# A change to a kernel

A Trainium2 kernel in raw Bass. Each change is traced through the code before it is run; then its result is given, and at the end why.

## The inputs

From the reference program:

~~~python
kernel_name = 'mk_gnn_preln_d2_gnn_r8_38e143'
~~~

The reference program's inputs, by name, type and shape:

~~~text
x: float32 [6250, 256]
src: int32 [100000]
dst: int32 [100000]
edge_attr_64: float32 [100000, 64]
edge_type_8: int32 [100000]
L0_gnn_G: float32 [256, 64]
L0_gnn_Wi: float32 [256, 256]
L0_gnn_bi: float32 [256]
L0_gnn_Wj: float32 [256, 256]
L0_gnn_bj: float32 [256]
L0_gnn_res_w1: float32 [3, 256, 256]
L0_gnn_res_b1: float32 [3, 256]
L0_gnn_res_w2: float32 [3, 256, 256]
L0_gnn_res_b2: float32 [3, 256]
L0_gnn_Wv: float32 [256, 256]
L0_gnn_bv: float32 [256]
L1_gnn_W_rel: float32 [3, 8, 256, 256]
L1_gnn_W_root: float32 [3, 256, 256]
L1_gnn_bias: float32 [3, 256]
~~~

## The kernel

This version passes the check below. Parts that the changes do not touch are left out, as marked.

~~~python
from contextlib import ExitStack
import concourse.bass as bass
from concourse import mybir
P = 128
N, E, D, RBF, REL, LAYERS, RES = 6250, 100000, 256, 64, 8, 3, 3
NT = -(-N // P)
NPAD = NT * P
TAILROWS = N - (NT - 1) * P
COLS = E // P // 4 * 4
REST = E - COLS * P
KC = COLS + 4
PIECE = 20
# ... lines 13 to 18 left out
SC, SW = 7 * P, 8 * P
# ... lines 20 to 26 left out
def wait(eng, sem, value):
    if not isinstance(value, int):
        eng.wait_ge(sem, value)
        if eng.engine in (mybir.EngineType.Activation, mybir.EngineType.DVE, mybir.EngineType.Pool):
            eng.nop(nofuse=True)
    elif value > 0:
        eng.wait_ge(sem, value)
class Sort:
# ... lines 35 to 38 left out
    def switch(self, pe, done):
        p, nc = self.p, self.p.nc
        pe.wait_ge(self.segment, done)
        for m in range(7):
            last = nc.tensor.transpose(p.wide[:, m * P:(m + 1) * P], p.Z[:, m * P:(m + 1) * P], p.ident[:, :])
# ... lines 44 to 51 left out
    def substep(self, dve, seg, i):
# ... lines 53 to 63 left out
            d = 1 << (n - 1 - i)
            if k < 7:
                a, o = (b[:, 0:SC].rearrange("p (g up h two d) -> p g up h two d", up=2, two=2, d=d, h=(1 << k) // (2 * d))
                        for b in (self.cur, out))
                self.exchange(a[:, :, 0, :, 0, :], a[:, :, 0, :, 1, :], o[:, :, 0, :, 0, :], o[:, :, 0, :, 1, :])
                last = self.exchange(a[:, :, 1, :, 0, :], a[:, :, 1, :, 1, :], o[:, :, 1, :, 1, :], o[:, :, 1, :, 0, :])
            else:
                a, o = cut(self.cur, SC, d), cut(out, SC, d)
                last = self.exchange(a[:, :, 0, :], a[:, :, 1, :], o[:, :, 0, :], o[:, :, 1, :])
        elif seg % 2 and i == 0:
            k = 8 + (seg - 1) // 2
            d = 1 << (k - 8)
            cols = SW if k > 14 else SC
            a, o, e = cut(p.wide, cols, d), cut(out, cols, d), p.E[:, 0:cols // 2].rearrange("p (g d) -> p g d", d=d)
            if k < 17:
                nc.vector.tensor_scalar(e[:, 0::2, :], a[:, 0::2, 1, :], -1.0, None, ALU.mult)
                self.stepped(dve, nc.vector.tensor_scalar(e[:, 1::2, :], a[:, 1::2, 0, :], -1.0, None, ALU.mult))
                wait(dve, self.step, self.steps)
                self.exchange(a[:, 0::2, 0, :], e[:, 0::2, :], o[:, 0::2, 0, :], o[:, 0::2, 1, :])
                last = self.exchange(a[:, 1::2, 1, :], e[:, 1::2, :], o[:, 1::2, 0, :], o[:, 1::2, 1, :])
            else:
                self.stepped(dve, nc.vector.tensor_scalar(e, a[:, :, 0, :], -1.0, None, ALU.mult))
                wait(dve, self.step, self.steps)
                last = self.exchange(a[:, :, 1, :], e, o[:, :, 0, :], o[:, :, 1, :])
        elif i == 0:
            d = P // 2
            a, o, e = cut(p.wide, SC, d), cut(out, SC, d), p.E[:, 0:SC // 2].rearrange("p (g d) -> p g d", d=d)
            self.stepped(dve, nc.vector.tensor_copy(e, a[:, :, 1, :]))
            wait(dve, self.step, self.steps)
            last = self.exchange(a[:, :, 0, :], e, o[:, :, 0, :], o[:, :, 1, :])
        else:
            d = (1 << (8 + (seg - 1) // 2 - 8 - i)) if seg % 2 else (P // 2 >> i)
            cols = SW if seg % 2 and 2 * d > P else SC
            a, o = cut(self.cur, cols, d), cut(out, cols, d)
            last = self.exchange(a[:, :, 0, :], a[:, :, 1, :], o[:, :, 0, :], o[:, :, 1, :])
        if out is p.Z:
            last.then_inc(self.segment, 1)
        else:
            self.stepped(dve, last)
        self.cur = out
    def listed(self, dve, seg):
        dve.wait_ge(self.turned, seg)
        self.stepped(dve, self.p.nc.vector.tensor_copy(self.p.E[:, 0:SC], self.p.wide[:, 0:SC]))
        wait(dve, self.step, self.steps)
class Program:
    def __init__(self, nc, ctx, a):
        self.nc, self.ctx, self.a = nc, ctx, a
        f32, i32, u8 = mybir.dt.float32, mybir.dt.int32, mybir.dt.uint8
        self.f32, self.i32, self.u8 = f32, i32, u8
        def sb(name, shape, dt=f32):
            return ctx.enter_context(nc.sbuf_tensor(name, shape, dt))
        self.xj_table = nc.dram_tensor("xj_table", [NPAD, D], f32, kind="Internal").ap()
        self.edges = nc.dram_tensor("edges", [E + P, FW], f32, kind="Internal").ap()
        self.xr = [nc.dram_tensor(f"xr{i}", [NPAD * REL, D], f32, kind="Internal").ap() for i in range(2)]
        self.X = sb("X", [P, NT * D])
        self.V = sb("V", [P, (NT + 1) * D])
        self.WT = sb("WT", [P, 9 * 512])
        self.R0 = sb("R0", [P, 2 * REL * D])
        self.GT = sb("GT", [P, D])
        self.bias9 = sb("bias9", [P, D])
        self.bcol = sb("bcol", [P, LAYERS * 2])
        self.b1, self.b1neg, self.b2 = (sb(n, [P, 2 * RES]) for n in ("b1", "b1neg", "b2"))
        self.roots = sb("roots", [P, LAYERS * 512])
        self.rows = sb("rows", [P, NCH], i32)
        self.node = sb("node", [P, NCH])
        self.flag_s, self.flag_d = sb("flag_s", [1, HALVES], i32), sb("flag_d", [1, HALVES], i32)
        self.iota = sb("iota", [P, P])
        self.ident = sb("ident", [P, P])
        self.ones = sb("ones", [P, P])
        self.lane = sb("lane", [P, 1])
        self.sign = sb("sign", [P, 1])
        self.epsc = sb("epsc", [P, 1])
        self.cnt = sb("cnt", [P, NT])
        self.padi = sb("padi", [P, NT], i32)
        self.padf = sb("padf", [P, NT])
        self.padm = sb("padm", [P, NT], u8)
        self.padkey = [sb(f"padkey{i}", [P, NT], i32) for i in range(2)]
        self.arena = sb("arena", [P, ADDR])
        self.at = 0
        K = [self.part(SW) for _ in range(4)]
# ... lines 144 to 152 stand in the diff
        assert self.at <= ADDR, self.at
        return self.arena[:, self.at - n:self.at]
    def sem(self, name):
        return self.ctx.enter_context(self.nc.semaphore(name))
    def count_step(self, dve, g, key, eq, counted):
        ALU = mybir.AluOpType
        wait(dve, counted, g - 1)
        self.nc.vector.tensor_scalar(eq[g % 2], key, self.iota[:, g:g + 1], 0.0, ALU.is_equal, ALU.add,
                                     accum_out=self.cnt[:, g:g + 1]).then_inc(counted, 1)
    def pads(self, dve, totals, ready, steps, keys):
        nc, ALU = self.nc, mybir.AluOpType
        dve.wait_ge(ready, 1)
        nc.vector.tensor_scalar(self.padi[:, :], totals, float(P - 1), None, ALU.add).then_inc(steps, 1)
        wait(dve, steps, 1)
        nc.vector.tensor_scalar(self.padi[:, :], self.padi[:, :], 7, 7, ALU.logical_shift_right,
                                ALU.logical_shift_left).then_inc(steps, 1)
        wait(dve, steps, 2)
        nc.vector.tensor_scalar(self.padf[:, :], self.padi[:, :], float(P), None, ALU.max).then_inc(steps, 1)
        wait(dve, steps, 3)
        nc.vector.scalar_tensor_tensor(self.padm[:, :], self.padf[:, :], self.lane[:, 0:1], totals, ALU.subtract,
                                       ALU.is_gt).then_inc(steps, 1)
        wait(dve, steps, 4)
        nc.vector.copy_predicated(self.K0[:, KC:KC + NT], self.padm[:, :], keys.bitcast(self.f32)).then_inc(steps, 1)
        wait(dve, steps, 5)
        nc.vector.tensor_scalar(self.K0[:, 0:SC], self.K0[:, 0:SC], self.sign[:, 0:1], None, ALU.mult).then_inc(steps, 1)
        wait(dve, steps, 6)
    def tile_flags(self, dve, flag, steps, base):
        nc, ALU = self.nc, mybir.AluOpType
        t_i, t_f, ne = self.Z[0:1, 0:NCH + 1].bitcast(self.i32), self.K0[0:1, 0:NCH + 1], self.K1[0:1, 0:NCH]
        key = self.E[0:1, 0:NCH + 1].bitcast(self.i32)
        nc.vector.tensor_scalar(t_i, key, 24, 63, ALU.logical_shift_right, ALU.bitwise_and).then_inc(steps, 1)
        wait(dve, steps, base + 1)
        nc.vector.tensor_copy(t_f, t_i).then_inc(steps, 1)
        wait(dve, steps, base + 2)
        nc.vector.tensor_tensor(ne, t_f[:, 0:NCH], t_f[:, 1:NCH + 1], ALU.not_equal).then_inc(steps, 1)
        wait(dve, steps, base + 3)
        nc.vector.scalar_tensor_tensor(ne, t_f[:, 0:NCH], 1.0, ne, ALU.add, ALU.mult).then_inc(steps, 1)
        wait(dve, steps, base + 4)
        four = ne.rearrange("p (h c) -> p h c", c=4)
        two = t_f[:, 0:NCH // 2].rearrange("p (c h) -> p c h", c=2)
        for k in range(2):
            nc.vector.scalar_tensor_tensor(two[:, k, :], four[:, :, 2 * k + 1], 64.0, four[:, :, 2 * k], ALU.mult,
                                           ALU.add).then_inc(steps, 1)
        wait(dve, steps, base + 6)
        nc.vector.scalar_tensor_tensor(flag[:, :], two[:, 1, :], 4096.0, two[:, 0, :], ALU.mult, ALU.add).then_inc(steps, 1)
        wait(dve, steps, base + 7)
    def join_stats(self, dve, stats, mean, var, tmp, sem, base):
        nc, ALU = self.nc, mybir.AluOpType
        s6 = stats.rearrange("p (t c) -> p t c", c=6)
        nc.vector.tensor_tensor(tmp, s6[:, :, 1], s6[:, :, 4], ALU.subtract).then_inc(sem, 1)
        nc.vector.tensor_tensor(mean, s6[:, :, 1], s6[:, :, 4], ALU.add).then_inc(sem, 1)
        wait(dve, sem, base + 2)
        nc.vector.scalar_tensor_tensor(tmp, tmp, D / 4.0, tmp, ALU.mult, ALU.mult).then_inc(sem, 1)
        nc.vector.tensor_scalar(mean, mean, 0.5, None, ALU.mult).then_inc(sem, 1)
        nc.vector.tensor_tensor(var, s6[:, :, 2], s6[:, :, 5], ALU.add).then_inc(sem, 1)
        wait(dve, sem, base + 5)
        nc.vector.tensor_tensor(var, var, tmp, ALU.add).then_inc(sem, 1)
        wait(dve, sem, base + 6)
        nc.vector.tensor_scalar(var, var, 1.0 / D, None, ALU.mult).then_inc(sem, 1)
        wait(dve, sem, base + 7)
    def prepare(self):
        nc, a, f32, i32 = self.nc, self.a, self.f32, self.i32
        ALU, ACT = mybir.AluOpType, mybir.ActivationFunctionType
        ds, bank = bass.ds, self.bank
        X, V, WT, R0, bias9 = self.X, self.V, self.WT, self.R0, self.bias9
        sem = self.sem
        s_pad, s_c = sem("p_pad"), sem("p_consts")
        s_x, s_ix, s_w, s_b = sem("p_x"), sem("p_indices"), sem("p_weights"), sem("p_biases")
        s_wt, s_wc = sem("p_transposed"), sem("p_wt_copied")
        s_ip, s_st, s_agg, s_ln, s_exp, s_nw = (sem("p_index_prep"), sem("p_stats"), sem("p_aggr"), sem("p_lnvar"),
                                                sem("p_rstd0"), sem("p_newton"))
        s_cnt, s_tot, s_pads, s_flag = sem("p_counted"), sem("p_totals"), sem("p_pads"), sem("p_flags")
        s_h, s_e, s_l = sem("p_h"), sem("p_exp"), sem("p_log")
        s_xs, s_tr, s_xst, s_mm, s_out = (sem("p_xs"), sem("p_xs_transposed"), sem("p_xst"), sem("p_projected"),
                                          sem("p_outputs"))
        s_ab, s_e2, s_l2 = sem("p_abs"), sem("p_exp2"), sem("p_log2")
        s_xjo = sem("p_xj_rows")
        s_wr = [sem(f"p_xj_written{i}") for i in range(3)]
        s_fl = [sem(f"p_f_loaded{i}") for i in range(2)]
        s_ts = [sem(f"p_edges_written{i}") for i in range(2)]
        s_rp, s_zr, s_sg = sem("p_repacked"), sem("p_zero_rows"), sem("p_sign")
# ... lines 234 to 236 left out
        dst = self.roots[:, 0:KC].bitcast(i32)
# ... lines 238 to 241 left out
        eq = [V[:, 5120 + k * KC:5120 + k * KC + KC // 4].bitcast(self.u8) for k in range(2)]
# ... lines 243 to 254 left out
        raw = [V[:, m * 512:(m + 1) * 512] for m in range(9)]
        rawg = V[:, 9 * 512:9 * 512 + D]
# ... lines 257 to 259 left out
        with nc.Block() as block:
            @block.gpsimd
            def _(eng):
# ... lines 263 to 273 left out
                for buf in (self.K0, self.K1, self.Z, self.E):
                    nc.gpsimd.iota(buf[:, SC:SW].bitcast(i32), pattern=[[0, P]], base=BIG, channel_multiplier=0).then_inc(s_c, 1)
# ... lines 276 to 282 left out
                nc.gpsimd.memset(self.ident[:, :], 0.0).then_inc(s_c, 1)
                nc.gpsimd.memset(self.ones[:, :], 1.0).then_inc(s_c, 1)
                nc.gpsimd.memset(self.epsc[:, :], EPS).then_inc(s_c, 1)
                nc.gpsimd.memset(V[:, NT * D:(NT + 1) * D], 0.0).then_inc(s_c, 1)
# ... lines 287 to 289 left out
                wait(eng, s_c, 20)
                nc.gpsimd.affine_select(out=self.ident[:, :], in_=self.ident[:, :], compare_op=ALU.not_equal, fill=1.0, base=0,
                                        pattern=[[-1, P]], channel_multiplier=1).then_inc(s_c, 1)
                wait(eng, s_ix, 16 * 9)
                for k in range(NPIECE + 1):
                    p = k % 2
                    wait(eng, s_fl[p], 16 * (k // 2 + 1) if k < NPIECE else 16 * (k // 2 + 2))
                    wait(eng, s_ts[p], 16 * (k // 2))
                    n = PIECE if k < NPIECE else 2
                    out = ts[p].rearrange("p (c w) -> p c w", w=FW)[:, 0:n, :]
                    nc.gpsimd.tensor_copy(out[:, :, 0:RBF], fs[p].rearrange("p (c r) -> p c r", r=RBF)[:, 0:n, :]).then_inc(s_rp, 1)
                    nc.gpsimd.tensor_copy(out[:, :, RBF].bitcast(i32), dst[:, k * PIECE:k * PIECE + n]).then_inc(s_rp, 1)
            @block.sync
            def _(sp):
# ... lines 304 to 329 left out
                for k in range(NPIECE + 1):
                    sp.wait_ge(s_rp, 2 * k + 2)
# ... lines 332 to 347 left out
            def _(act):
# ... lines 349 to 368 left out
                for m in range(9):
                    wait(act, s_wt, m + 1)
                    nc.scalar.activation(WT[:, m * 512:(m + 1) * 512], bank[m % 4][:, :], ACT.Copy).then_inc(s_wc, 1)
                wait(act, s_wt, 10)
                nc.scalar.activation(self.GT[:, :], bank[1][:, 0:D], ACT.Copy).then_inc(s_wc, 1)
# ... lines 374 to 389 left out
                def turned(t):
                    wait(act, s_tr, t + 1)
                    wait(act, s_mm, t - 1)
                    nc.scalar.activation(xst[t % 2], bank[t % 2][:, 0:D], ACT.Copy).then_inc(s_xst, 1)
# ... lines 394 to 419 left out
            def _(pe):
                pe.wait_ge(s_w, 16 * 11)
                pe.wait_ge(s_c, 21)
                for m in range(9):
                    wait(pe, s_wc, m - 3)
                    for kh in range(2):
                        for nh in range(2):
                            last = nc.tensor.transpose(bank[m % 4][:, kh * D + nh * P:kh * D + nh * P + P],
                                                       raw[m][:, nh * D + kh * P:nh * D + kh * P + P], self.ident[:, :])
                    last.then_inc(s_wt, 1)
                pe.wait_ge(s_wc, 6)
                for nh in range(2):
                    last = nc.tensor.transpose(bank[1][:, nh * P:(nh + 1) * P], rawg[:, nh * P:(nh + 1) * P], self.ident[:, :])
# ... lines 433 to 437 left out
                def front(t, p):
                    pe.wait_ge(s_xs, t + 1)
                    wait(pe, s_xst, t - 1)
                    for h in range(2):
                        last = nc.tensor.transpose(bank[p][:, h * P:(h + 1) * P], xsb[p][:, h * P:(h + 1) * P], self.ident[:, :])
                    last.then_inc(s_tr, 1)
                def back(t, p):
# ... lines 445 to 447 left out
                    for mh in range(2):
                        o = out[:, mh * P:(mh + 1) * P]
                        nc.tensor.matmul(o, bias9[:, mh * P:(mh + 1) * P], self.ident[:, 0:1].to_broadcast([P, P]),
                                         start=(mh == 0), stop=False, skip_group_check=True)
                        for k in range(2):
                            nc.tensor.matmul(o, WT[:, k * D + mh * P:k * D + mh * P + P], xst[p][:, k * P:(k + 1) * P],
                                             start=False, stop=True, skip_group_check=True)
                    o = out[:, D:2 * D]
                    nc.tensor.matmul(o, self.ident[:, 1:2].to_broadcast([P, P]), bias9[:, :], start=False, stop=False,
                                     skip_group_check=True)
                    for k in range(2):
                        last = nc.tensor.matmul(o, xst[p][:, k * P:(k + 1) * P], WT[:, 512 + k * D:512 + (k + 1) * D],
                                                start=False, stop=True, skip_group_check=True)
# ... lines 461 to 469 left out
            def _(dve):
# ... lines 471 to 474 left out
                nc.vector.tensor_copy(self.wide[:, SC:SW], self.K0[:, SC:SW]).then_inc(s_ip, 1)
# ... lines 476 to 493 left out
                nc.vector.scalar_tensor_tensor(eidc, src, float(REL), typ, ALU.mult, ALU.add).then_inc(s_ip, 1)
# ... lines 495 to 528 left out
                def back(t, p):
# ... lines 530 to 533 left out
                    nc.vector.scalar_tensor_tensor(V[:, t * D:(t + 1) * D], bank[2 + p][:, 0:D], 0.0, lb[p][:, 0:D],
# ... lines 535 to 558 left out
    def flags(self, pe, table, q):
        word = pe.value_load(table[0:1, bass.ds(q, 1)], min_val=0, max_val=(1 << 24) - 1)
        return [((word >> (6 * k)) & 63).with_bounds(min_val=0, max_val=NT) for k in range(4)]
    def interactions(self):
        nc, f32, i32 = self.nc, self.f32, self.i32
        ALU, ACT = mybir.AluOpType, mybir.ActivationFunctionType
        ds, bank, sem = bass.ds, self.bank, self.sem
        V = self.V
# ... lines 567 to 571 left out
        fT = [self.roots[:, k * 4 * P:(k + 1) * 4 * P] for k in range(2)]
        eq = [self.roots[:, 1024 + k * KC // 4:1024 + (k + 1) * KC // 4].bitcast(self.u8) for k in range(2)]
# ... lines 574 to 580 left out
        with nc.Block() as block:
            @block.gpsimd
            def _(eng):
                nc.gpsimd.iota(self.K0[:, KC:SC].bitcast(i32), pattern=[[0, SC - KC]], base=DUMMY + E,
                               channel_multiplier=1).then_inc(s_init, 1)
                def filters(g):
                    for k in range(8):
                        H, j = 2 * g + k // 4, k % 4
                        if j == 0:
                            wait(eng, s_tr, H - 8 + 1)
                            wait(eng, s_msg, 2 * (H - 8) + 2)
                        eng.indirect_dma_start(out=FR[H % 8][:, j * FW:(j + 1) * FW], out_offset=None, in_=self.edges,
                                               in_offset=bass.IndirectOffsetOnAxis(ap=self.eid[:, 4 * H + j:4 * H + j + 1], axis=0),
                                               bounds_check=E + P - 1, oob_is_err=False).then_inc(s_fr[H % 8], 16)
                def atoms(g):
                    for k in range(8):
                        H, j = 2 * g + k // 4, k % 4
                        if j == 0:
                            wait(eng, s_fr[H % 8], 64 * (H // 8 + 1))
                            wait(eng, s_msg, 2 * (H - 4) + 2)
                        eng.indirect_dma_start(out=xj[H % 4][:, j * D:(j + 1) * D], out_offset=None, in_=self.xj_table,
# ... lines 602 to 610 left out
            def _(pe):
                def seed(t):
                    nc.tensor.matmul(bank[0][:, 0:D], self.ident[:, :], V[:, ds(t * D, D)], start=True, stop=True,
                                     skip_group_check=True)
                def transposes(i, h):
# ... lines 616 to 618 left out
                    pe.nop(nofuse=True)
                    for c in range(4):
                        last = nc.tensor.transpose(bank[1 + h % 2 * 3][0:RBF, c * P:(c + 1) * P],
                                                   FR[k][:, c * FW:c * FW + RBF], self.ident[:, :])
                    last.then_inc(s_tr, 1)
                def body(i, last=False, sorting=None):
                    for h in range(8):
# ... lines 626 to 630 left out
                        for pr in range(2):
                            wait(pe, s_msg, 16 * i + 2 * h + pr - 1)
                            for j in range(2):
                                mm = nc.tensor.matmul(bank[2 + pr][:, j * D:(j + 1) * D],
                                                      fT[h % 2][0:RBF, (2 * pr + j) * P:(2 * pr + j + 1) * P],
                                                      self.GT[0:RBF, :], start=(j == 0), stop=True,
                                                      skip_group_check=True)
# ... lines 638 to 640 left out
                        for c in range(4):
# ... lines 642 to 644 left out
                            for mh in range(2):
                                mm = nc.tensor.matmul(bank[0][:, mh * P:(mh + 1) * P],
                                                      msg[pr % 4][:, c % 2 * D + mh * P:c % 2 * D + (mh + 1) * P],
                                                      hot[h % 4][:, c * P:(c + 1) * P], start=False, stop=True,
                                                      skip_group_check=True)
# ... lines 650 to 655 left out
                with pe.Fori(1, 3) as i:
# ... lines 657 to 660 left out
                with pe.Fori(4, 14) as i:
                    body(i, sorting=i - 4)
                sort.switch(pe, len(SEGS))
                with pe.Fori(14, BODIES - 1) as i:
# ... lines 665 to 667 left out
            def _(act):
                with act.Fori(0, NT) as t:
                    wait(act, s_tile, t + 1)
                    nc.scalar.activation(V[:, ds(t * D, D)], bank[0][:, 0:D], ACT.Copy).then_inc(s_taken, 1)
# ... lines 672 to 726 left out
    def finish(self):
        nc, f32, i32 = self.nc, self.f32, self.i32
        ALU, ACT = mybir.AluOpType, mybir.ActivationFunctionType
        ds, bank, sem = bass.ds, self.bank, self.sem
        X, V, WT, R0, bias9 = self.X, self.V, self.WT, self.R0, self.bias9
# ... lines 732 to 734 left out
        xts = part(1024)
        xro = [part(REL * D) for _ in range(2)]
# ... lines 737 to 746 left out
        xr2 = self.xr[0].rearrange("(n r) d -> n (r d)", r=REL)
        NBLK = -(-NT // 4)
        tiles = lambda b: min(4, NT - 4 * b) if isinstance(b, int) else 4
        with nc.Block() as block:
            @block.sync
            def _(sp):
                for k in range(2):
                    sp.dma_start(R0[:, k * REL * D:(k + 1) * REL * D].rearrange("p (r d) -> p r d", d=D),
                                 self.a["L1_gnn_W_rel"][0, :, k * P:(k + 1) * P, :].rearrange("r p d -> p r d")).then_inc(s_rel0, 16)
                for k in range(LAYERS):
                    sp.dma_start(self.roots[:, k * 512:(k + 1) * 512].rearrange("p (h d) -> p h d", h=2),
                                 self.a["L1_gnn_W_root"][k, :, :].rearrange("(h p) d -> p h d", p=P)).then_inc(s_rel0, 16)
                def write(b):
                    for j in range(tiles(b)):
# ... lines 761 to 763 left out
                        sp.dma_start(xr2[ds(t * P, P), :], xro[j % 2]).then_inc(s_wr[j % 2], 16)
                with sp.Fori(0, NBLK - 1) as b:
                    write(b)
                write(NBLK - 1)
# ... lines 768 to 770 left out
            def _(pe):
                def layer(b, m, src, done):
                    n = tiles(b) * P
                    for mh in range(2):
                        o = bank[mh][:, 0:n]
                        for k in range(2):
                            last = nc.tensor.matmul(o, WT[:, m * 512 + k * D + mh * P:m * 512 + k * D + mh * P + P], src(k),
                                                    start=(k == 0), stop=True, skip_group_check=True)
                    last.then_inc(done, 1)
                def transform(b, j):
                    t = 4 * b + j
                    pe.wait_ge(s_xt, t + 1)
                    for c in range(4):
# ... lines 784 to 787 left out
                        for k in range(2):
                            last = nc.tensor.matmul(bank[4 + c][:, :], xts[:, j * D + k * P:j * D + (k + 1) * P],
                                                    R0[:, k * REL * D + c * 512:k * REL * D + (c + 1) * 512],
                                                    start=(k == 0), stop=(k == 1))
                        last.then_inc(s_mr, 1)
                def chain(b, before):
                    nb = tiles(b)
                    vb = V[:, ds(4 * b * D, nb * D)].rearrange("p (t k n) -> p k t n", k=2, n=P)
                    for r in range(RES):
# ... lines 797 to 799 left out
                        layer(b, 2 + r, lambda k: vb[:, k, :, :], s_m1)
# ... lines 801 to 807 left out
                    for j in range(nb):
# ... lines 809 to 813 left out
                        nc.tensor.matmul(o, self.ident[:, 8:9].to_broadcast([P, P]), bias9[:, :], start=True, stop=False,
                                         skip_group_check=True)
                        for k in range(2):
                            last = nc.tensor.matmul(o, H[:, k * 512 + j * P:k * 512 + (j + 1) * P],
                                                    WT[:, 8 * 512 + k * D:8 * 512 + (k + 1) * D], start=False, stop=True,
                                                    skip_group_check=True)
                        last.then_inc(s_n, 1)
                    for j in range(nb):
# ... lines 822 to 825 left out
                        for k in range(2):
                            last = nc.tensor.transpose(bank[2 + j % 2][:, D + k * P:D + (k + 1) * P],
                                                       t1[:, j * D + k * P:j * D + (k + 1) * P], self.ident[:, :])
                        last.then_inc(s_t2, 1)
                for r in range(RES):
                    for mh in range(2):
                        for k in range(2):
                            m = (5 + r) * 512 + k * D + mh * P
                            last = nc.tensor.matmul(bank[7][:, 2 * r + mh:2 * r + mh + 1], WT[:, m:m + P],
                                                    self.b1[:, 2 * r + k:2 * r + k + 1], start=(r == mh == k == 0), stop=True,
                                                    skip_group_check=True)
# ... lines 837 to 840 left out
                with pe.Fori(2, NBLK - 1) as b:
                    chain(b, b - 1)
                chain(NBLK - 1, NBLK - 2)
                for j in range(tiles(NBLK - 1)):
                    transform(NBLK - 1, j)
            @block.scalar
            def _(act):
                nc.scalar.preload_act_table_set("natural_log_exp_and_others")
                def evac(b, j):
# ... lines 850 to 852 left out
                    for c in (0, 2):
                        wait(act, s_mr, 4 * t + c + 1)
                        nc.scalar.activation(xro[j % 2][:, c * 512:(c + 1) * 512], bank[4 + c][:, :], ACT.Copy).then_inc(s_ea, 1)
                def chain(b, before):
                    nb = tiles(b)
                    n = nb * P
                    for r in range(RES):
# ... lines 860 to 863 left out
                        for mh in range(2):
                            nc.scalar.activation(t1[:, mh * 512:mh * 512 + n], bank[mh][:, 0:n], ACT.Abs,
                                                 bias=self.b1[:, 2 * r + mh:2 * r + mh + 1]).then_inc(s_abs, 1)
# ... lines 867 to 875 left out
                    vb = V[:, ds(4 * b * D, nb * D)].rearrange("p (t k n) -> p k t n", k=2, n=P)
                    both = t1.rearrange("p (k n) -> p k n", k=2)[:, :, 0:n]
                    nc.scalar.activation(both.rearrange("p k (t n) -> p k t n", n=P), vb, ACT.Abs).then_inc(s_abs, 1)
# ... lines 879 to 891 left out
                    for j in range(nb):
                        nc.scalar.activation(t1[:, j * D:(j + 1) * D], X[:, ds((4 * b + j) * D, D)], ACT.Relu,
                                             bias=rst[:, 4 + j:5 + j], scale=rst[:, j:j + 1]).then_inc(s_h2, 1)
                    for j in range(nb):
                        t = 4 * b + j
                        wait(act, s_xt, t + 1)
                        nc.scalar.activation(V[:, ds(t * D, D)], xts[:, j * D:(j + 1) * D], ACT.Copy).then_inc(s_vt, 1)
                chain(0, None)
                chain(1, 0)
                with act.Fori(2, NBLK - 1) as b:
                    chain(b, b - 1)
                chain(NBLK - 1, NBLK - 2)
                for j in range(tiles(NBLK - 1)):
                    evac(NBLK - 1, j)
            @block.vector
            def _(dve):
# ... lines 908 to 914 left out
                def chain(b, before):
                    nb = tiles(b)
                    n = nb * P
                    vb = V[:, ds(4 * b * D, nb * D)].rearrange("p (t k n) -> p k t n", k=2, n=P)
                    for r in range(RES):
# ... lines 920 to 924 left out
                        for mh in range(2):
                            last = nc.vector.scalar_tensor_tensor(H[:, mh * 512:mh * 512 + n], bank[mh][:, 0:n],
                                                                  self.b1neg[:, 2 * r + mh:2 * r + mh + 1],
                                                                  t1[:, mh * 512:mh * 512 + n], ALU.max, ALU.add)
                        last.then_inc(s_h, 1)
                        if before is not None and r < tiles(before):
                            evac(before, r)
                        wait(dve, s_m2, RES * b + r + 1)
                        for mh in range(2):
                            last = nc.vector.scalar_tensor_tensor(vb[:, mh, :, :],
                                                                  bank[mh][:, 0:n].rearrange("p (t n) -> p t n", n=P),
                                                                  self.b2[:, 2 * r + mh:2 * r + mh + 1], vb[:, mh, :, :],
                                                                  ALU.add, ALU.add)
                        last.then_inc(s_v, 1)
                    wait(dve, s_v, RES * b + RES)
                    wait(dve, s_log, 4 * b + 4)
                    for mh in range(2):
                        last = nc.vector.scalar_tensor_tensor(H[:, mh * 512:mh * 512 + n].rearrange("p (t n) -> p t n", n=P),
                                                              vb[:, mh, :, :], 0.0,
                                                              t1[:, mh * 512:mh * 512 + n].rearrange("p (t n) -> p t n", n=P),
                                                              ALU.max, ALU.add)
                    last.then_inc(s_h, 1)
                    if before is not None:
                        evac(before, 3)
                    for j in range(nb):
                        t = 4 * b + j
                        wait(dve, s_n, t + 1)
                        xt = X[:, ds(t * D, D)]
                        nc.vector.tensor_tensor(xt, xt, bank[2 + j % 2][:, 0:D], ALU.add).then_inc(s_x, 1)
                        wait(dve, s_x, t + 1)
                        nc.vector.bn_stats(rst[:, 24 + 6 * j:30 + 6 * j], xt).then_inc(s_st, 1)
                    wait(dve, s_st, 4 * b + nb)
                    self.join_stats(dve, rst[:, 24:24 + 6 * nb], rst[:, 8:8 + nb], rst[:, 12:12 + nb], rst[:, 20:20 + nb],
                                    s_ag, 7 * b)
                    r_, q_, w_ = rst[:, 0:nb], rst[:, 4:4 + nb], rst[:, 16:16 + nb]
                    wait(dve, s_r0, b + 1)
                    nc.vector.tensor_tensor(w_, r_, r_, ALU.mult).then_inc(s_nw, 1)
                    wait(dve, s_nw, 5 * b + 1)
                    nc.vector.scalar_tensor_tensor(w_, rst[:, 12:12 + nb], EPS, w_, ALU.add, ALU.mult).then_inc(s_nw, 1)
                    wait(dve, s_nw, 5 * b + 2)
                    nc.vector.tensor_scalar(w_, w_, -0.5, 1.5, ALU.mult, ALU.add).then_inc(s_nw, 1)
                    wait(dve, s_nw, 5 * b + 3)
                    nc.vector.tensor_tensor(r_, r_, w_, ALU.mult).then_inc(s_nw, 1)
                    wait(dve, s_nw, 5 * b + 4)
                    nc.vector.scalar_tensor_tensor(q_, rst[:, 8:8 + nb], -1.0, r_, ALU.mult, ALU.mult).then_inc(s_nw, 1)
                    if before is not None:
                        wait(dve, s_mr, 16 * before + 16)
                        wait(dve, s_vt, 4 * b)
                    for j in range(nb):
                        t = 4 * b + j
                        wait(dve, s_t2, t + 1)
                        nc.vector.tensor_copy(xts[:, j * D:(j + 1) * D], bank[2 + j % 2][:, D:2 * D]).then_inc(s_xt, 1)
                nc.vector.tensor_scalar(self.b1neg[:, :], self.b1[:, :], -1.0, None, ALU.mult).then_inc(s_c1, 1)
                wait(dve, s_c0, 1)
                nc.vector.tensor_tensor(self.b2[:, :], self.b2[:, :], bank[7][:, 0:2 * RES], ALU.add).then_inc(s_c1, 1)
                wait(dve, s_c1, 2)
                chain(0, None)
                chain(1, 0)
                with dve.Fori(2, NBLK - 1) as b:
                    chain(b, b - 1)
                chain(NBLK - 1, NBLK - 2)
                for j in range(tiles(NBLK - 1)):
                    evac(NBLK - 1, j)
    def relational_layer(self, l):
        nc, a, f32, i32 = self.nc, self.a, self.f32, self.i32
        ALU, ACT = mybir.AluOpType, mybir.ActivationFunctionType
        ds, bank, sem = bass.ds, self.bank, self.sem
        X, V = self.X, self.V
        last_layer = l == LAYERS - 1
        self.at = 0
        ring = [self.part(4 * D) for _ in range(8)]
        hot = [self.WT[:, k * 4 * P:(k + 1) * 4 * P] for k in range(8)]
        xro = [self.part(REL * D) for _ in range(2)]
        xts = self.part(D)
        roots = [self.roots[:, 512 * k:512 * (k + 1)] for k in range(LAYERS)]
        rel = self.R0[:, :]
        table = self.xr[l % 2]
        nxt = self.xr[(l + 1) % 2].rearrange("(n r) d -> n (r d)", r=REL)
        nm = f"r{l}_"
        s_in = self.s_in
        def arrived(body):
# ... lines 1006 to 1011 stand in the diff
            s_w, s_ea = sem(nm + "weights"), sem(nm + "rel_out")
            s_wr = [sem(f"{nm}written{i}") for i in range(2)]
        with nc.Block() as block:
            @block.sync
            def _(sp):
                if not last_layer:
                    for k in range(2):
                        sp.dma_start(rel[:, k * REL * D:(k + 1) * REL * D].rearrange("p (r d) -> p r d", d=D),
                                     a["L1_gnn_W_rel"][l + 1, :, k * P:(k + 1) * P, :].rearrange("r p d -> p r d")).then_inc(s_w, 16)
                    def write(t, p):
                        sp.wait_ge(s_ea, 4 * t + 15)
                        sp.dma_start(nxt[ds(t * P, P), :], xro[p]).then_inc(s_wr[p], 16)
                    with sp.Fori(0, NT // 2) as i:
                        write(2 * i, 0)
                        write(2 * i + 1, 1)
                    write(NT - 1, 0)
                    sp.wait_ge(s_wr[0], 16 * (NT - NT // 2))
                    sp.wait_ge(s_wr[1], 16 * (NT // 2))
                    sp.wait_ge(s_w, 32)
                else:
                    G = 7
                    with sp.Fori(0, NT // G - 1) as i:
                        sp.wait_ge(s_res, i + 1)
                        sp.dma_start(a["out"][ds(i * G * P, G * P), :].rearrange("(t p) d -> p t d", p=P),
                                     X[:, ds(i * G * D, G * D)].rearrange("p (t d) -> p t d", d=D)).then_inc(s_out, 16)
                    sp.wait_ge(s_res, NT // G)
                    sp.dma_start(a["out"][(NT - G) * P:(NT - 1) * P, :].rearrange("(t p) d -> p t d", p=P),
                                 X[:, (NT - G) * D:(NT - 1) * D].rearrange("p (t d) -> p t d", d=D)).then_inc(s_out, 16)
                    sp.dma_start(a["out"][(NT - 1) * P:N, :], X[0:TAILROWS, (NT - 1) * D:NT * D]).then_inc(s_out, 16)
                    sp.wait_ge(s_out, 16 * (NT // G + 1))
            @block.gpsimd
            def _(eng):
                for c in range(NCH):
                    H, j = divmod(c, 4)
                    if j == 0:
                        wait(eng, s_agg, 4 * (H - 8) + 4)
                    eng.indirect_dma_start(out=ring[H % 8][:, j * D:(j + 1) * D], out_offset=None, in_=table,
                                           in_offset=bass.IndirectOffsetOnAxis(ap=self.rows[:, c:c + 1], axis=0),
                                           bounds_check=N * REL - 1, oob_is_err=False).then_inc(s_in[H % 8], 16)
# ... lines 1051 to 1056 stand in the diff
                                            self.node[:, 4 * H:4 * H + 4].unsqueeze(2).to_broadcast([P, 4, P]),
                                            ALU.is_equal).then_inc(s_hot, 1)
                if last_layer:
                    G = 7
                    wait(dve, s_kept, NT + 2)
                    with dve.Fori(0, NT // G) as i:
                        xg = X[:, ds(i * G * D, G * D)]
                        nc.vector.tensor_tensor(xg, xg, V[:, ds(i * G * D, G * D)], ALU.add).then_inc(s_res, 1)
            @block.scalar
            def _(act):
                def take(t):
                    wait(act, s_tile, t + 1)
                    for mh in range(2):
                        last = nc.scalar.activation(V[:, ds(t * D + mh * P, P)], bank[0][:, mh * P:(mh + 1) * P], ACT.Relu,
                                                    bias=self.bcol[:, 2 * l + mh:2 * l + mh + 1])
                    last.then_inc(s_taken, 1)
                def out(t, p):
                    if last_layer:
                        wait(act, s_mr, t + 1)
                        wait(act, s_xt, t + 2)
                        nc.scalar.activation(V[:, ds(t * D, D)], bank[1][:, 0:D], ACT.Copy).then_inc(s_kept, 1)
                        return
                    for c in range(4):
                        wait(act, s_mr, 4 * t + c + 1)
                        if c == 0:
                            if not isinstance(t, int):
                                wait(act, s_wr[p], 8 * (t - p))
                            elif t >= 2:
                                wait(act, s_wr[p], 16 * (t // 2))
                        nc.scalar.activation(xro[p][:, c * 512:(c + 1) * 512], bank[4 + c][:, :], ACT.Copy).then_inc(s_ea, 1)
                def hand(t):
                    wait(act, s_taken, t + 1)
                    nc.scalar.activation(xts, V[:, ds(t * D, D)], ACT.Copy).then_inc(s_xt, 1)
                def tile(t, p):
# ... lines 1091 to 1096 stand in the diff
                hand(0)
                tile(1, 1)
                tile(2, 0)
                tile(3, 1)
                with act.Fori(2, NT // 2) as i:
                    tile(2 * i, 0)
                    tile(2 * i + 1, 1)
                tile(NT - 1, 0)
                out(NT - 1, 0)
# ... lines 1106 to 1116 stand in the diff
                        pe.wait_ge(s_kept, t2)
                        for k in range(2):
# ... lines 1119 to 1131 stand in the diff
                with pe.Fori(0, BODIES) as i:
                    for h in range(8):
                        fl = self.flags(pe, self.flag_d, BODY // 4 * i + h)
                        pe.wait_ge(s_hot, 8 * i + h + 1)
                        pe.wait_ge(s_in[h], arrived(i + 1))
                        for c in range(4):
                            for mh in range(2):
                                mm = nc.tensor.matmul(bank[0][:, mh * P:(mh + 1) * P],
                                                      ring[h][:, c * D + mh * P:c * D + (mh + 1) * P],
                                                      hot[h][:, c * P:(c + 1) * P], start=False, stop=True,
                                                      skip_group_check=True)
                            mm.then_inc(s_agg, 1)
                            self.tile_end(pe, fl[c], BODY * i + 4 * h + c, s_agg, s_tile, s_taken, seed, use)
                use(NT + 1)
    def skewed(self, eng, front, back):
        front(0, 0)
        front(1, 1)
        back(0, 0)
        front(2, 0)
        back(1, 1)
        with eng.Fori(1, NT // 2) as i:
            front(2 * i + 1, 1)
            back(2 * i, 0)
            front(2 * i + 2, 0)
            back(2 * i + 1, 1)
        back(NT - 1, 0)
def build(nc, a):
    with ExitStack() as ctx:
        p = Program(nc, ctx, a)
        p.prepare()
        p.interactions()
        p.finish()
        for l in range(LAYERS):
            p.relational_layer(l)
_INS = ["x", "src", "dst", "edge_attr_64", "edge_type_8", "L0_gnn_G", "L0_gnn_Wi", "L0_gnn_bi", "L0_gnn_Wj",
        "L0_gnn_bj", "L0_gnn_res_w1", "L0_gnn_res_b1", "L0_gnn_res_w2", "L0_gnn_res_b2", "L0_gnn_Wv", "L0_gnn_bv",
        "L1_gnn_W_rel", "L1_gnn_W_root", "L1_gnn_bias"]
def kernel(**inputs):
    import numpy as _np
    import concourse.bacc as _bacc
    from concourse import mybir as _mybir
    from concourse.bass_utils import run_bass_kernel_spmd as _run
    nc = _bacc.Bacc("TRN2", target_bir_lowering=False, num_devices=1)
    arrays, args = {}, {}
    for name in _INS:
        x = _np.ascontiguousarray(inputs[name])
        arrays[f"in_{name}_dram"] = x
        args[name] = nc.dram_tensor(f"in_{name}_dram", x.shape, _mybir.dt.from_np(x.dtype), kind="ExternalInput").ap()
    args["out"] = nc.dram_tensor("out_0_dram", (N, D), _mybir.dt.float32, kind="ExternalOutput").ap()
    build(nc, args)
    r = _run(nc, [arrays], core_ids=[0])
    return r.results[0]["out_0_dram"]
~~~

## The check

Each version is built for the chip and then run in the instruction-level simulator with its race detector on. The run must end, and the outputs must be finite and agree with the reference within bounds. A version can fail by a data race, a semaphore race, a deadlock, NaN or inf, wrong values, a read of memory that it has not written, or a refusal by the build. The simulator fills memory that was never written with NaN and refuses most reads of bytes that still belong to an earlier tile. The race detector takes semaphore waits and drains, with what follows from them, as order. Queue order serves between TensorE's matmuls and transposes, except in the row-tile case below; on another engine it does not order a compute instruction's write after an earlier compute instruction's read, whatever the distance. It also counts as data races, when nothing orders them, two engines on one PSUM bank and 32-partition quadrant, reads included; two matmuls from different row tiles of one tiling mode into one bank and quadrant; and two Pool instructions in which different Q7 cores both read or both write the same 16 partitions, the cores being counted from each operand's start partition. A wait on an engine's compute instruction covers its earlier compute instructions. Most reads of SBUF or PSUM bytes last written under another tensor's name are refused, padding included.

## Change 1, to the kernel above

~~~diff
--- before.py
+++ after.py
@@ -144,9 +144,10 @@
         self.K0, self.K1, self.Z, self.E = K
         self.dkey = self.part(KC).bitcast(i32)
         self.shared = self.at
-        self.wide = ctx.enter_context(nc.psum_tensor("wide", [P, SW], f32))
-        self.bank = [ctx.enter_context(nc.psum_tensor(f"bank{i}", [P, 512], f32)) for i in range(6)]
-        self.bank += [self.wide[:, k * 512:(k + 1) * 512] for k in range(2)]
+        self.bank = [ctx.enter_context(nc.psum_tensor(f"bank{i}", [P, 512], f32)) for i in range(4)]
+        self.upper = ctx.enter_context(nc.psum_tensor("upper", [P, 2048], f32))
+        self.bank += [self.upper[:, k * 512:(k + 1) * 512] for k in range(4)]
+        self.wide = self.upper[:, 1024:2048]
         self.s_in = [self.sem(f"gathered{k}") for k in range(8)]
     def part(self, n):
         self.at += n
@@ -1006,6 +1007,16 @@
             return 64 * (body + BODIES * l)
         s_hot, s_agg, s_tile, s_taken = sem(nm + "hot"), sem(nm + "agg"), sem(nm + "tile"), sem(nm + "taken")
         s_xt, s_mr = sem(nm + "xt"), sem(nm + "rel")
+        s_rp, s_re = sem(nm + "root_products"), sem(nm + "roots_kept")
+        NBLK = -(-NT // 4)
+        def block_of(b):
+            n = min(4, NT - 4 * b)
+            return n * P, V[:, 4 * b * D:(4 * b + n) * D].rearrange("p (t k n) -> p k t n", k=2, n=P)
+        def keep(eng, copy, mh):
+            for b in range(NBLK):
+                n, vb = block_of(b)
+                wait(eng, s_rp, b + 1)
+                copy(vb[:, mh, :, :], bank[1 + b % 2 * 3 + mh][:, 0:n].rearrange("p (t n) -> p t n", n=P)).then_inc(s_re, 1)
         if last_layer:
             s_kept, s_res, s_out = sem(nm + "kept"), sem(nm + "residual"), sem(nm + "out")
         else:
@@ -1051,6 +1062,7 @@
             @block.vector
             def _(dve):
                 iota = self.iota[:, :].unsqueeze(1).to_broadcast([P, 4, P])
+                keep(dve, nc.vector.tensor_copy, 0)
                 for H in range(HALVES):
                     wait(dve, s_agg, 4 * (H - 8) + 4)
                     nc.vector.tensor_tensor(hot[H % 8].rearrange("p (c n) -> p c n", n=P), iota,
@@ -1091,6 +1103,7 @@
                     take(t)
                     out(t - 1, 1 - p)
                     hand(t)
+                keep(act, lambda out, in_: nc.scalar.activation(out, in_, ACT.Copy), 1)
                 act.sem_inc(s_xt, 1)
                 act.sem_inc(s_kept if last_layer else s_ea, 2 if last_layer else 11)
                 take(0)
@@ -1106,11 +1119,19 @@
             @block.tensor
             def _(pe):
                 def seed(t):
-                    for mh in range(2):
-                        for k in range(2):
-                            nc.tensor.matmul(bank[0][:, mh * P:(mh + 1) * P], roots[l][:, k * D + mh * P:k * D + mh * P + P],
-                                             V[:, ds(t * D + k * P, P)], start=(mh == 0 and k == 0), stop=True,
-                                             skip_group_check=True)
+                    nc.tensor.matmul(bank[0][:, 0:D], self.ident[:, :], V[:, ds(t * D, D)], start=True, stop=True,
+                                     skip_group_check=True)
+                def root_products():
+                    for b in range(NBLK):
+                        n, vb = block_of(b)
+                        wait(pe, s_re, 2 * b - 2)
+                        for mh in range(2):
+                            for k in range(2):
+                                last = nc.tensor.matmul(bank[1 + b % 2 * 3 + mh][:, 0:n],
+                                                        roots[l][:, k * D + mh * P:k * D + mh * P + P], vb[:, k, :, :],
+                                                        start=(k == 0), stop=(k == 1))
+                        last.then_inc(s_rp, 1)
+                    pe.wait_ge(s_re, 2 * NBLK)
                 def use(t2):
                     pe.wait_ge(s_xt, t2)
                     if last_layer:
@@ -1119,13 +1140,14 @@
                             last = nc.tensor.transpose(bank[1][:, k * P:(k + 1) * P], xts[:, k * P:(k + 1) * P], self.ident[:, :])
                         last.then_inc(s_mr, 1)
                         return
-                    for c in range(4):
+                    pe.nop(nofuse=True)
+                    with pe.Fori(0, 4) as c:
                         pe.wait_ge(s_ea, 4 * t2 + c)
                         for k in range(2):
-                            last = nc.tensor.matmul(bank[4 + c][:, :], xts[:, k * P:(k + 1) * P],
-                                                    rel[:, k * REL * D + c * 512:k * REL * D + (c + 1) * 512],
-                                                    start=(k == 0), stop=(k == 1))
+                            last = nc.tensor.matmul(self.upper[:, ds(c * 512, 512)], xts[:, k * P:(k + 1) * P],
+                                                    rel[:, ds(k * REL * D + c * 512, 512)], start=(k == 0), stop=(k == 1))
                         last.then_inc(s_mr, 1)
+                root_products()
                 if not last_layer:
                     pe.wait_ge(s_w, 32)
                 seed(0)
~~~

### Trace

1. The hunks in order.
 - Program: PSUM becomes `bank0..3` plus `upper` [P,2048]. `bank[4..7]` are 512-column slices of `upper`, and `wide` is `upper[:, 1024:2048]`.
 - relational_layer: new semaphores `s_rp`, `s_re`; `NBLK`; `block_of`; and `keep`, which waits on `s_rp`, copies a bank into V and increments `s_re`.
 - Vector stream: `keep(..., 0)` before the `hot` loop.
 - Scalar stream: `keep(..., 1)` before the two `sem_inc` lines and `take(0)`.
 - Tensor stream: `seed` becomes an identity matmul. `root_products` writes banks 1,2 and 4,5. The four products of `use` run in a `Fori` over `upper` and `rel` with register offsets. `root_products()` runs first.

2. PSUM space and names. Four banks of 2 KiB plus 8 KiB make 16 KiB, exactly the eight banks the Trainium skill gives in "PSUM — Partial Sum Buffer". `wide` covers columns 1024 to 2047, which are `bank[6]` and `bank[7]`, the same aliasing as before. Does any reader see bytes under another name? Writers and readers of `bank[4..7]` and `wide` all go through `upper`, so no name mismatch appears. `wide` is now a slice rather than a tensor, and the printed uses index it with `[:, a:b]` or pass it to `cut`. `cut` is left out, but it also receives `out` and `self.cur`, which include slices of `arena`. This closes.

3. Arithmetic of the new form. N=6250 gives NT=49 and NBLK=13. `block_of(0)` gives n=512 over V columns 0 to 1023; `block_of(6)` gives 512 over 6144 to 7167; `block_of(12)` gives min(4,1)=1 tile, n=128, columns 12288 to 12543. The old seed put sum over k of roots[k,mh].T @ V[t,k] in `bank[0]` at mh*P. The new product puts the same sum for four tiles in one bank, and `keep` puts it in `vb[:, mh, t, :]`, which is V column t*D+mh*P. Identity.T @ V[t] then gives `bank[0][:, 0:D]` in the same order. A possible `seed(NT)` would read the tile after the last, which `memset(V[:, NT*D:...], 0.0)` made zero; roots times zero was zero too. Values agree.

4. Operands of `root_products`. The output has at most 512 fp32, one bank. The moving operand `vb[:, k, :, :]` is [P,4,128], the form `layer` uses in `finish`. `start=(k == 0)` opens each group in its own bank, and the mh groups lie in different banks, so no written-bit is cleared under another group. The copies read PSUM on VectorE and ScalarE and write SBUF fp32. Legal.

5. In-place update of V. Could a copy overwrite V while PE still reads it? Block b's copies wait `s_rp >= b+1`. The increment sits on the last of the block's four matmuls, and the Trainium skill's "TensorE: Matmul & The Clock Gate" states that matmuls complete in program order. All four reads of block b precede the writes, and later blocks read other columns. This closes.

6. The readers at the end. `pe.wait_ge(s_re, 2 * NBLK)` waits for 26, and the total of increments is 13 from VectorE plus 13 from ScalarE. Only all of them together reach 26, so `seed(0)` sees every product. `take(0)` follows a tile that PE finishes after this wait. This closes.

7. Reuse of banks inside `root_products`. `bank[1 + b % 2 * 3 + mh]` gives block 0 banks 1,2; block 1 banks 4,5; block 2 banks 1,2; block 12 banks 1,2. The guard is `wait(pe, s_re, 2 * b - 2)`. At b=0 the value is -2 and at b=1 it is 0, so neither waits. At b=2 it waits for 2, at b=6 for 10, at b=12 for 22.

8. Does `s_re >= 2` mean that both copies of block 0 ended? `s_re` receives `+1` from VectorE for mh=0 and `+1` from ScalarE for mh=1, and nothing orders these streams against each other. PE has issued blocks 0 and 1 without a wait, so `s_rp` can be 2 already. VectorE then passes `wait(s_rp, 1)` and copies bank 1, then passes `wait(s_rp, 2)` and copies bank 4. That gives `s_re` = 2 with ScalarE at zero. The mirrored case with ScalarE ahead also gives 2. The wait can therefore be met by {V0,A0}, {V0,V1} or {A0,A1}.

9. Consequence. With {V0,V1}, PE starts block 2's matmuls into banks 1 and 2 while ScalarE may still read bank 2 for block 0. No other wait in the PE stream stands between. At b=6 the threshold is 10: VectorE may hold 6 (blocks 0 to 5) and ScalarE 4 (blocks 0 to 3), so block 4's bank 2 is unread. At b=12, 12+10=22 shows the same gap. Does an `s_rp` threshold limit the lead enough? It limits each engine to b increments, but b + (b-2) equals exactly 2b-2, so the bound does not exclude the case.

10. Would timing hide it? The two copies of 512 columns take similar time, so an actual run probably alternates and computes right values. The order, however, rests on speed alone, and the check looks at semaphore order.

11. The `use` loop. `upper[:, ds(c * 512, 512)]` for c=0..3 reaches columns 0 to 2047, and `rel` columns reach 2048+1536+512=4096, the width of R0. Each trip stays within one bank. The waits remain `4 * t2 + c` and the increments remain four per tile. ScalarE reads `bank[4 + c]`, under the same name. The initial 11 on `s_ea` is unchanged and comes after `keep`, while PE reaches `use` only after `root_products`, so no cycle appears. `rel` is loaded under `s_w`, still waited for before `seed(0)`. `tile_end` is left out.

12. Deadlock. PE at b waits for `2 * b - 2` copies, out of those of blocks up to b-1, whose `s_rp` is already given, and the copying engines have no earlier wait. No cycle.

13. Weighing. The build and values look sound. The fault is the shared counter `s_re` at b=2 of layer 0: a wait that unordered increments of two engines can meet in different sets. It lies in the wait itself, ahead of the dependent matmul on bank 2, whose bank race is the follow-on. The forecast is a semaphore race, with a data race on bank 2 as the second possibility.

Verdict before the run: it fails with a semaphore race (chance of passing: 8 in 100).

### Result

The version failed with a semaphore race.

~~~text
SemaphoreRace: DVE (I-22648) increments semaphore 213:r0_roots_kept from 2 to 3 and is not ordered after PE (I-23295)'s wait for it >= 2, which can be met by Activation (I-23082) (incremented it to 2) and also by this update: on hardware the wait may pass after either.
~~~

## Why change 1 failed

Another version passed the same check. Against the failing version:

~~~diff
--- before.py
+++ after.py
@@ -1007,7 +1007,7 @@
             return 64 * (body + BODIES * l)
         s_hot, s_agg, s_tile, s_taken = sem(nm + "hot"), sem(nm + "agg"), sem(nm + "tile"), sem(nm + "taken")
         s_xt, s_mr = sem(nm + "xt"), sem(nm + "rel")
-        s_rp, s_re = sem(nm + "root_products"), sem(nm + "roots_kept")
+        s_rp, s_re = sem(nm + "root_products"), [sem(nm + "roots_kept" + k) for k in ("_dve", "_act")]
         NBLK = -(-NT // 4)
         def block_of(b):
             n = min(4, NT - 4 * b)
@@ -1016,7 +1016,7 @@
             for b in range(NBLK):
                 n, vb = block_of(b)
                 wait(eng, s_rp, b + 1)
-                copy(vb[:, mh, :, :], bank[1 + b % 2 * 3 + mh][:, 0:n].rearrange("p (t n) -> p t n", n=P)).then_inc(s_re, 1)
+                copy(vb[:, mh, :, :], bank[1 + b % 2 * 3 + mh][:, 0:n].rearrange("p (t n) -> p t n", n=P)).then_inc(s_re[mh], 1)
         if last_layer:
             s_kept, s_res, s_out = sem(nm + "kept"), sem(nm + "residual"), sem(nm + "out")
         else:
@@ -1124,14 +1124,15 @@
                 def root_products():
                     for b in range(NBLK):
                         n, vb = block_of(b)
-                        wait(pe, s_re, 2 * b - 2)
                         for mh in range(2):
+                            wait(pe, s_re[mh], b - 1)
                             for k in range(2):
                                 last = nc.tensor.matmul(bank[1 + b % 2 * 3 + mh][:, 0:n],
                                                         roots[l][:, k * D + mh * P:k * D + mh * P + P], vb[:, k, :, :],
                                                         start=(k == 0), stop=(k == 1))
                         last.then_inc(s_rp, 1)
-                    pe.wait_ge(s_re, 2 * NBLK)
+                    for mh in range(2):
+                        pe.wait_ge(s_re[mh], NBLK)
                 def use(t2):
                     pe.wait_ge(s_xt, t2)
                     if last_layer:
~~~

`keep` runs on VectorE with mh=0 and on ScalarE with mh=1, and both end in `.then_inc(s_re, 1)`. TensorE guards bank reuse with `wait(pe, s_re, 2 * b - 2)`. The first real value is 2, at b=2. By then `s_rp` can be 2, so each copier may already have finished its copies of blocks 0 and 1. The count 2 can come from both block 0 copies, or from two copies by one engine.

In the reported run Activation (I-23082) made it 2 and DVE (I-22648) then made it 3. That is likely VectorE's block 1 copy, since one earlier increment would be its block 0 copy. Nothing orders it after TensorE's wait, nor after the Activation increment that the wait counted. The deciding rule is the message's: the wait can be met by either increment.

The repair gives each engine its own semaphore in `s_re[mh]`, waits `b - 1` before the matmuls into that engine's bank, and waits for `NBLK` on each at the end. Count b-1 now means that this engine's block b-2 copy is done, so the hazard is cured.

A chip could be harmed (not run). If VectorE is two copies ahead, TensorE writes bank 2 while ScalarE reads block 0 from it, or overwrites it unread. The Trainium skill's "PSUM — Partial Sum Buffer" gives a same-bank, same-quadrant overlap as `PSUM_COLLISION` with wrong data.

The trace in hindsight. Step 8 decided it, by listing the sets that meet `s_re >= 2`, and step 9 carried it to bank 2. Recounted: the waits are 2, 10 and 22 at b=2, 6 and 12; 6+4=10 and 12+10=22; the final 13+13=26 is met only by all copies. Step 10's similar copy times were a guess; the message's Activation increment to 2 followed by a DVE increment to 3 agrees with alternation but does not measure them. The possible data race on bank 2 has the same cause and is absent from the passing version. That version keeps `upper`, `wide` and the `Fori` in `use`, so its pass settles steps 2 and 11 for this check, including the doubts over the left-out `cut` and `tile_end`.

To carry over. When two engines increment one semaphore and a third waits for a partial total before reusing their buffers, list every set of increments that can reach that total; here b copies by one engine and b-2 by the other could reach 2b-2 just as b-1 from each could.
